# A change to a kernel

A Trainium2 kernel in raw Bass. Each change is traced through the code before it is run; then its result is given, and at the end why.

## The reference

~~~python
import numpy as np
import jax
import jax.numpy as jnp
def _softmax(x, axis=-1):
    return jax.nn.softmax(x, axis=axis)
def _gelu(x):
    return jax.nn.gelu(x, approximate=True)
def _silu(x):
    return jax.nn.silu(x)
def _sigmoid(x):
    return jax.nn.sigmoid(x)
def _layernorm(x, axis=-1, eps=1e-05):
    m = jnp.mean(x, axis=axis, keepdims=True)
    v = jnp.var(x, axis=axis, keepdims=True)
    return (x - m) / jnp.sqrt(v + eps)
def _scatter_add(tgt, idx, src, axis=0):
    return tgt.at[idx].add(src)
def _segment_sum(src, seg, n):
    return jax.ops.segment_sum(src, seg, n)
kernel_name = 'mk_xattn_ffn_d1_seqx_r4_2b3bef'
def setup_inputs(seed: int=0):
    np.random.seed(seed)
    _w = jnp.asarray
    def _rec_inputs():
        import jax
        import jax.numpy as jnp
        _rk = jax.random.key(seed)
        x = -0.0003929 + 0.9999 * jax.random.normal(jax.random.fold_in(_rk, 1), (8, 512, 512), jnp.float32)
        _lenS = 512 - jax.random.randint(jax.random.fold_in(_rk, 7), (8,), 0, max(1, 512 // 4) + 1, jnp.int32)
        _lenS2 = 1601 - jax.random.randint(jax.random.fold_in(_rk, 8), (8,), 0, max(1, 1601 // 4) + 1, jnp.int32)
        _ctx_2048P = jax.random.normal(jax.random.fold_in(_rk, 11), (8, 16, 512), jnp.float32)
        _ctx_2048c = jax.random.dirichlet(jax.random.fold_in(_rk, 511), 0.3 * jnp.ones((16,), jnp.float32), (8, 1601))
        _ctx_2048t = jnp.einsum('bsk,bkd->bsd', _ctx_2048c, _ctx_2048P)
        _ctx_2048t = _ctx_2048t * jax.lax.rsqrt(jnp.mean(jnp.square(_ctx_2048t)) + 1e-12) * 0.953939
        ctx_2048 = -0.000514642 + 1.00011 * (_ctx_2048t + 0.3 * jax.random.normal(jax.random.fold_in(_rk, 611), (8, 1601, 512), jnp.float32))
        return (x, ctx_2048)
    x, ctx_2048 = _rec_inputs()
    def _L0_xattn_setup():
        import jax, jax.numpy as jnp
        import numpy as np
        NUM_HEADS = 16
        def _qdq(x):
            s = jnp.maximum(jnp.max(jnp.abs(x), axis=-1, keepdims=True) / 127.0, 1e-08)
            return jnp.clip(jnp.round(x / s), -127.0, 127.0) * s
        key = jax.random.key(seed)
        ks = jax.random.split(key, 8)
        B, N, M, D = (2, 1024, 128, 512)
        w_std = 0.02
        return {'x': jax.random.normal(ks[0], (B, N, D), jnp.float32), 'cond': jax.random.normal(ks[1], (B, M, D), jnp.float32), 'wq': jax.random.normal(ks[2], (D, D), jnp.float32) * w_std, 'bq': jax.random.normal(ks[3], (D,), jnp.float32) * w_std, 'wkv': jax.random.normal(ks[4], (2 * D, D), jnp.float32) * w_std, 'bkv': jax.random.normal(ks[5], (2 * D,), jnp.float32) * w_std, 'wp': jax.random.normal(ks[6], (D, D), jnp.float32) * w_std, 'bp': jax.random.normal(ks[7], (D,), jnp.float32) * w_std}
    _L0_xattn_all = _L0_xattn_setup()
    _L0_xattn_in = {k: v for k, v in _L0_xattn_all.items() if k in ('wq', 'bq', 'wkv', 'bkv', 'wp', 'bp')}
    del _L0_xattn_all
    def _L0_ffn_setup():
        import jax, jax.numpy as jnp
        import numpy as np
        B, S, D = (4, 512, 512)
        E, K, M = (8, 2, 256)
        key = jax.random.key(seed)
        k0, k1, k2, k3, k4 = jax.random.split(key, 5)
        d_scale = D ** (-0.5)
        m_scale = M ** (-0.5)
        return {'x': jax.random.normal(k0, (B, S, D), jnp.float32), 'w_gate': jax.random.normal(k1, (D, E), jnp.float32) * d_scale, 'wi_0': jax.random.normal(k2, (E, D, M), jnp.float32) * d_scale, 'wi_1': jax.random.normal(k3, (E, D, M), jnp.float32) * d_scale, 'wo': jax.random.normal(k4, (E, M, D), jnp.float32) * m_scale}
    _L0_ffn_all = _L0_ffn_setup()
    _L0_ffn_in = {k: v for k, v in _L0_ffn_all.items() if k in ('w_gate', 'wi_0', 'wi_1', 'wo')}
    del _L0_ffn_all
    return {'x': x, 'ctx_2048': ctx_2048, 'L0_xattn_wq': _L0_xattn_in['wq'], 'L0_xattn_bq': _L0_xattn_in['bq'], 'L0_xattn_wkv': _L0_xattn_in['wkv'], 'L0_xattn_bkv': _L0_xattn_in['bkv'], 'L0_xattn_wp': _L0_xattn_in['wp'], 'L0_xattn_bp': _L0_xattn_in['bp'], 'L0_ffn_w_gate': _L0_ffn_in['w_gate'], 'L0_ffn_wi_0': _L0_ffn_in['wi_0'], 'L0_ffn_wi_1': _L0_ffn_in['wi_1'], 'L0_ffn_wo': _L0_ffn_in['wo']}
def reference(x, ctx_2048, L0_xattn_wq, L0_xattn_bq, L0_xattn_wkv, L0_xattn_bkv, L0_xattn_wp, L0_xattn_bp, L0_ffn_w_gate, L0_ffn_wi_0, L0_ffn_wi_1, L0_ffn_wo):
    import jax
    import jax.numpy as jnp
    def _L0_xattn_ref(x, cond, wq, bq, wkv, bkv, wp, bp):
        import jax, jax.numpy as jnp
        import numpy as np
        NUM_HEADS = 16
        def _qdq(x):
            s = jnp.maximum(jnp.max(jnp.abs(x), axis=-1, keepdims=True) / 127.0, 1e-08)
            return jnp.clip(jnp.round(x / s), -127.0, 127.0) * s
        B, N, C = x.shape
        M = cond.shape[1]
        H = NUM_HEADS
        Dh = C // H
        q = _qdq(x) @ _qdq(wq).T + bq
        kv = cond @ wkv.T + bkv
        k, v = jnp.split(kv, 2, axis=-1)
        q = q.reshape(B, N, H, Dh)
        k = k.reshape(B, M, H, Dh)
        v = v.reshape(B, M, H, Dh)
        scale = 1.0 / np.sqrt(Dh)
        attn = jax.nn.softmax(jnp.einsum('bnhd,bmhd->bhnm', q, k) * scale, axis=-1)
        o = jnp.einsum('bhnm,bmhd->bnhd', attn, v).reshape(B, N, C)
        out = _qdq(o) @ _qdq(wp).T + bp
        return out
    def _L0_ffn_ref(x, w_gate, wi_0, wi_1, wo):
        import jax, jax.numpy as jnp
        import numpy as np
        B, S, D = (4, 512, 512)
        E, K, M = (8, 2, 256)
        b, s, d = x.shape
        e = w_gate.shape[1]
        xf = x.reshape(-1, d)
        logits = jnp.dot(xf, w_gate)
        top_logits, top_idx = jax.lax.top_k(logits, K)
        weights = jax.nn.softmax(top_logits, axis=-1)
        flat_idx = top_idx.reshape(-1)
        sort_order = jnp.argsort(flat_idx)
        token_ids = sort_order // K
        sorted_x = jnp.take(xf, token_ids, axis=0)
        group_sizes = jnp.bincount(flat_idx, length=E).astype(jnp.int32)
        h0 = jax.lax.ragged_dot(sorted_x, wi_0, group_sizes)
        h1 = jax.lax.ragged_dot(sorted_x, wi_1, group_sizes)
        inter = jax.nn.silu(h0) * h1
        out_sorted = jax.lax.ragged_dot(inter, wo, group_sizes)
        unsort = jnp.argsort(sort_order)
        out = jnp.take(out_sorted, unsort, axis=0).reshape(-1, K, d)
        out = jnp.einsum('tkd,tk->td', out, weights)
        return out.reshape(b, s, d)
    x = x + _L0_xattn_ref(_layernorm(x, axis=-1), ctx_2048, L0_xattn_wq, L0_xattn_bq, L0_xattn_wkv, L0_xattn_bkv, L0_xattn_wp, L0_xattn_bp)
    x = x + _L0_ffn_ref(_layernorm(x, axis=-1), L0_ffn_w_gate, L0_ffn_wi_0, L0_ffn_wi_1, L0_ffn_wo)
    return x
_drawn_inputs = setup_inputs
def setup_inputs(seed=0):
    import zlib
    import numpy as np
    out = dict(_drawn_inputs(seed))
    spreads = {}
    factors = {'L0_xattn_bq': 38.053}
    for name, (base, spread) in spreads.items():
        noise = np.random.default_rng([zlib.crc32(name.encode()), seed]).standard_normal(out[name].shape)
        drawn = base * np.exp(spread * noise) if base else spread * noise
        out[name] = jnp.asarray(drawn.astype(out[name].dtype))
    for name, factor in factors.items():
        out[name] = (out[name] * factor).astype(out[name].dtype)
    return out
~~~

## The kernel

This version passes the check below. Parts that the changes do not touch are left out, as marked.

~~~python
import itertools
from contextlib import ExitStack, contextmanager
import concourse.bass as bass
from concourse import mybir
F32 = mybir.dt.float32
F16 = mybir.dt.float16
BF16 = mybir.dt.bfloat16
I32 = mybir.dt.int32
U32 = mybir.dt.uint32
ALU = mybir.AluOpType
ACT = mybir.ActivationFunctionType
AX = mybir.AxisListType
P = 128
B, N, C = 8, 512, 512
M = 1601
H, DH = 16, 32
E, TOPK, FF = 8, 2, 256
CC = C // P
QT = N // P
HB = P // DH
NBLK = H // HB
KT = -(-M // P)
TAIL = M - (KT - 1) * P
VC = 2 * DH + 1
# ... lines 25 to 32 left out
        def sem(name):
            sems.append(held.enter_context(nc.semaphore(name)))
            return sems[-1]
# ... lines 36 to 42 left out
        self.eng, self.sem, self.n = eng, sem, 0
# ... lines 44 to 52 left out
def make_constants(nc, held):
# ... lines 54 to 59 left out
    with phase(nc) as (block, sem):
        filled, cut = sem("filled"), sem("cut")
        @block.gpsimd
        def _(pool):
            pool.memset(k["ones"][:, :], 1.0).then_inc(filled, 1)
            pool.wait_ge(filled, 1)
            pool.affine_select(out=k["id32"][:, :], in_=k["ones"][:, :], compare_op=ALU.is_equal, fill=0.0,
                               base=0, pattern=[[-1, P]], channel_multiplier=1).then_inc(cut, 1)
        @block.vector
        def _(dve):
            dve.wait_ge(cut, 1)
            dve.tensor_copy(k["id16"][:, :], k["id32"][:, :])
# ... lines 72 to 80 left out
TERMS = 3
GROUP = 2
GROUPS = -(-KT // GROUP)
SLOTS = HB * GROUPS
# ... lines 85 to 90 stand in the diff
STACK_CUTS = [0, KEY_CUTS[3], M]
LATE_GROUP = KEY_CUTS[3] // (GROUP * P)
JOB_ORDER = [("k", 0), ("k", 1), ("v", 0), ("k", 2), ("v", 1), ("k", 3), ("v", 2), ("v", 3)]
FIRST_ORDER = [("k", 0), ("k", 1), ("k", 2), ("v", 0), ("k", 3), ("v", 1), ("v", 2), ("v", 3)]
FIRST_JOBS = [28, 31, 34, 37, 39, 42, 44, 46]
FIRST_QUERIES = [29, 48, 50, 52]
FIRST_CONTEXT = [10, 16, 24, 30]
NRAW = 4
BANKS = 3
SUM_LOW, SUM_HIGH = 0.5, float(2 ** 20)
OUT_HIGH = 1e30
TT = B * N // P
TILES = (B * N * TOPK + E * (P - 1)) // P
assert B * N * TOPK % P == 0
def group_tiles(g):
# ... lines 106 to 111 stand in the diff
    return [width] * (TERMS * CC * (1 if kind == "k" else len(RANGE_TILES[r])))
OUT_SLOTS = dict(round=0, ints=3, flip=4, project=10, stats=24)
OUT_SLOTS_END = dict(load=0, bias=4, round=0, ints=1, turn=2, stats=8)
NORM_SLOTS = dict(centre=0, high=1, low=2, xn_flip=4, xn_store=6, gate=16)
NORM_SLOTS_END = dict(centre=0, high=1, low=2, xn_turn=3, xn_store=3)
QUANT_SLOTS = dict(q_round=0, q_ints=3, q_flip=4)
QUANT_SLOTS_FIRST = dict(q_round=0, q_ints=1, q_turn=2)
FOLLOWS = {
    "gate": dict(logits=1), "project": dict(y=1, bp_add=2, x_add=6, x2_store=11), "q_project": dict(q_u=1, q_high=4, q_low=5, q_store=8),
# ... lines 121 to 127 left out
FIRST, END = -64, LAST + 48
class Plan:
    def __init__(self):
        self.table = {}
        for b in range(B):
            main = b > 0
            at = NBLK * (b - 1) * SLOTS if main else FIRST
            self.put("q_load", b, 0, at)
            self.put("q_aggregate", b, 0, at + (14 if main else 9))
            self.put("q_norm", b, 0, at + (15 if main else 9))
            self.put("q_scales", b, 0, at + (31 if main else 20))
            if main:
                self.put("sx_store", b, 0, at + 36)
                self.put("sx_load", b, 0, at + 58)
            for m in range(QT):
                self.put("q_stats", b, m, at + (6 + 2 * m if main else 6))
# ... lines 144 to 152 stand in the diff
            self.put("aggregate", b, 0, at + (88 if main else 29))
            self.put("norm", b, 0, at + (88 if main else 29))
            for m in range(QT):
                self.put("amax", b, m, at + (18 + 2 * m if main else 6 + m))
                for name, d in (OUT_SLOTS if main else OUT_SLOTS_END).items():
                    self.put(name, b, m, at + d + (28 + 12 * m if main else 11 + 3 * m))
                for name, d in (NORM_SLOTS if main else NORM_SLOTS_END).items():
                    self.put(name, b, m, at + d + (100 + 8 * m if main else 30 + 3 * m))
# ... lines 161 to 165 left out
        slices = {}
        self.end = {}
        for u in range(UNITS):
# ... lines 169 to 180 left out
            for job in new:
                for m, step in enumerate(steps_of(job)):
                    spent += step
                    s = at + min(sum(e < spent - 0.5 for e in slot_end), SLOTS - 1)
                    slices.setdefault(s, []).append((job, m))
# ... lines 186 to 193 stand in the diff
        for name, x in (("small", 24), ("wq_scale", 11), ("wq_ints", 19), ("wq_turn", 20), ("wq_copy", 27), ("sx_turn", 21),
                        ("sx_copy", 26), ("kv_high_k", 17), ("kv_low_k", 25), ("kv_high_v", 27), ("kv_low_v", 28)):
            self.put(name, 0, 0, FIRST + x)
        for c in range(CC):
            self.put("wp_amax", 0, c, 7 + c)
            self.put("wp_scaled", 0, c, 13 + c)
        for name, x in (("wp_inverse", 12), ("wp_round", 18), ("wp_row", 22)):
            self.put(name, 0, 0, x)
        for half in range(2):
            self.put("wp_ints", 0, half, 20 + half)
            self.put("wp_turn", 0, half, 26 + 4 * half)
        self.work, self.bank, self.turn, self.finish = {}, {}, {}, {}
        free_from, count = [FIRST] * BANKS, [0] * BANKS
        waiting, alone_until = [], FIRST
        def start(job, until):
            n = min(range(BANKS), key=lambda n: free_from[n])
# ... lines 210 to 227 stand in the diff
                self.finish[job] = len(self.finish) + 1
                self.work.setdefault(s, []).append((job, None))
                for name, d in (FOLLOWS if inside else FOLLOWS_END)[job[0]].items():
                    self.put(name, job[1], job[2], s + d)
        assert not waiting
    def put(self, name, b, m, s):
        assert FIRST <= s < END, (name, b, m, s)
        self.table.setdefault((name, s), []).append((b, m))
    def at(self, name, s):
        return self.table.get((name, s), [])
def attention_pass(nc, k, t):
    plan = Plan()
    with phase(nc) as (block, sem):
        scores, shifted, lows, used = (sem("a_" + x) for x in ("scores", "exp", "lows", "used"))
        projected, highs = sem("a_projected"), sem("a_highs")
# ... lines 243 to 264 left out
            sem("a_" + x) for x in ("biases_in", "rows_in", "biases", "gate_high", "kv_in", "kv_high", "kv_low"))
        wq_in, wq_rounded, wq_ints, wq_turned, wq_copied, wp_in, wp_rounded, wp_ints, sx_cut, sx_turned, sx_made = (
            sem("a_" + x) for x in ("wq_in", "wq_rounded", "wq_ints", "wq_turned", "wq_copied", "wp_in", "wp_rounded",
# ... lines 268 to 273 stand in the diff
        w_q = [[t["p_low"][2 * n + half][:, :].bitcast(BF16).rearrange("p (t c) -> p t c", t=2) for half in range(2)]
               for n in range(2)]
        w_q[1] = [t["xn_parts"][half][:, :, :].bitcast(BF16) for half in range(2)]
# ... lines 277 to 287 left out
        def high_of(kind, u, r):
            return 8 * u + (JOB_ORDER if u else FIRST_ORDER).index((kind, r)) + 1
        def wait_matmuls(eng, job):
            eng.wait_ge(projected, plan.finish[job])
        def wait_freed(eng, job):
            eng.wait_ge(free[plan.bank[job]], plan.turn[job] + 1)
        def freed(job):
            return free[plan.bank[job]]
        def bank(job):
            return t["ps_p"][plan.bank[job]]
# ... lines 298 to 312 left out
        def stack_keys(eng, u, h, heads, landed):
            wait_freed(eng, ("k", u, 2 + h))
            a, e = STACK_CUTS[h], STACK_CUTS[h + 1]
            for j in heads:
                for s in range(TERMS):
                    eng.dma_start(t["k_stack"][u % 2][s * DH:(s + 1) * DH, j, a:e],
                                  t["k_parts"][j * DH:(j + 1) * DH, s % 2, a:e]).then_inc(landed, 16)
        def wait_keys(eng, u, h):
            by_pool = TERMS * HB // 2 if u % 2 == 0 and h == 0 else 0
            eng.wait_ge(keys_in[h][u % 2], 16 * (TERMS * HB * (u // 2 + 1) - by_pool))
# ... lines 323 to 332 left out
        def _(sp):
            def load_queries(v):
# ... lines 335 to 337 left out
                b, kb = v // NBLK, v % NBLK
                for s in range(TERMS):
                    sp.dma_start(t["q_stack"][v % 2][s * DH:(s + 1) * DH, :, :],
                                 t["q_t"][1 if s == 2 else 0, kb, :, b * N:(b + 1) * N]
                                 .rearrange("(j d) n -> d j n", d=DH)).then_inc(queries_in[v % 2], 16)
            for s in range(FIRST, END):
                for b, _ in plan.at("q_load", s):
                    if b >= 1:
                        for n in range(2):
                            sp.wait_ge(q_out[n], 32 * (NBLK // 2) * b)
# ... lines 348 to 372 left out
                for b, kb in plan.at("q_store", s):
# ... lines 374 to 377 left out
                    sp.dma_start(t["q_full"][kb, :, b * N:(b + 1) * N], t["xm"][:, kb, :]).then_inc(q_out[i % 2], 16)
                for b, m in plan.at("q_flip", s):
                    i = b * QT + m
                    sp.wait_ge(q_ints, i + 1)
                    if m == 0:
                        wait_freed(sp, ("q_project", b - 1, NBLK - 1))
# ... lines 384 to 414 left out
        def _(pe):
            def do_scores(s):
# ... lines 417 to 419 left out
                if s % SLOTS == 0:
                    wait_keys(pe, v, 0)
                    pe.wait_ge(queries_in[v % 2], 16 * TERMS * (v // 2 + 1))
                if s % SLOTS == LATE_GROUP:
                    wait_keys(pe, v, 1)
                for n, kt in enumerate(group_tiles(g)):
                    r = rows_of(kt)
                    mm = pe.matmul(t["ps_s"][s % 2][0:r, n * N:(n + 1) * N],
                                   t["k_stack"][v % 2][0:TERMS * DH, j, kt * P:kt * P + r],
                                   t["q_stack"][v % 2][0:TERMS * DH, j, :], start=True, stop=True)
                mm.then_inc(scores, 1)
            def begin(job):
                if plan.turn[job] >= 1:
                    pe.wait_ge(freed(job), plan.turn[job])
            def project_keys(job, m):
                _, u, r = job
                c, term = m // TERMS, m % TERMS
                w_part, x_part = (0, 0, 1)[term], (0, 1, 0)[term]
                c0, a, e = u % NBLK * P, KEY_CUTS[r], KEY_CUTS[r + 1]
                if m == 0:
# ... lines 440 to 442 left out
                    wait_split(pe, CC * (4 * (u // NBLK) + r + 1))
                mm = pe.matmul(bank(job)[:, 0:e - a], t["wkv"][:, w_part, c, c0:c0 + P], t["ctx"][:, x_part, c, a:e],
                               start=(m == 0), stop=(m == TERMS * CC - 1))
                if m == TERMS * CC - 1:
                    mm.then_inc(projected, 1)
            def project_values(job, m):
                _, u, r = job
                n, m = m // (TERMS * CC), m % (TERMS * CC)
                kt = RANGE_TILES[r][n]
                c0 = C + u % NBLK * P
                c, term = m // TERMS, m % TERMS
                w_part, x_part = (0, 0, 1)[term], (0, 1, 0)[term]
                if n == 0 and m == 0:
                    begin(job)
                    if u == 0 and r == 0:
                        pe.wait_ge(kv_low, 2 * CC)
# ... lines 459 to 467 stand in the diff
                pe.wait_ge(o_ints, b * QT + m + 1)
                ps = bank(job)[:, :].bitcast(BF16)
                for c in range(CC):
                    mm = pe.transpose(ps[:, c * P:(c + 1) * P], t["oq"][:, c * P:(c + 1) * P], k["idb"][:, :])
                mm.then_inc(projected, 1)
            def project_outputs(job):
# ... lines 474 to 479 left out
                for c in range(CC):
                    mm = pe.matmul(bank(job)[:, :], t["oq_t"][:, c, :], t["wp_t"][:, c, :], start=(c == 0),
                                   stop=(c == CC - 1))
                mm.then_inc(projected, 1)
            def turn_normed(job):
# ... lines 485 to 489 left out
                for part in range(2):
                    for c in range(CC):
                        at = (part * CC + c) * P
                        mm = pe.transpose(ps[:, at:at + P], t["xn_parts"][i % 2][:, part, c * P:(c + 1) * P],
                                          k["id16"][:, :])
                mm.then_inc(projected, 1)
            def project_gate(job):
# ... lines 497 to 502 left out
                for part in range(2):
                    for c in range(CC):
                        mm = pe.matmul(bank(job)[:, 0:2 * E], t["xn_t"][(b * QT + m) % 2][:, part, c, :], t["gate"][:, c, :],
                                       start=(part == 0 and c == 0), stop=(part == 1 and c == CC - 1))
                mm.then_inc(projected, 1)
            def turn_queries(job):
# ... lines 509 to 512 left out
                for c in range(CC):
                    mm = pe.transpose(ps[:, c * P:(c + 1) * P], t["xq"][:, c * P:(c + 1) * P], k["idb"][:, :])
                mm.then_inc(projected, 1)
            def project_queries(job):
                _, b, kb = job
# ... lines 518 to 524 left out
                for c in range(CC):
                    mm = pe.matmul(bank(job)[:, :], t["wq_t"][:, c, kb * P:(kb + 1) * P], t["xq_t"][:, c, :],
                                   start=(c == 0), stop=(c == CC - 1))
                mm.then_inc(projected, 1)
            def do_values(s):
# ... lines 530 to 535 left out
                for n, kt in enumerate(group_tiles(g)):
                    r = rows_of(kt)
                    if j == 0 and kt * P in KEY_CUTS:
                        wait_freed(pe, ("v", v, KEY_CUTS.index(kt * P)))
                    val = t["v"][v % 2][0:r, kt, j, :]
                    for low, part in enumerate((p_high, t["p_low"][s % NP])):
                        for q in range(QT):
                            mm = pe.matmul(t["ps_o"][:, q * VC:(q + 1) * VC],
# ... lines 544 to 546 left out
                mm.then_inc(used, 1)
            def turn_wp(job):
# ... lines 549 to 552 left out
                for c in range(2):
                    for n in range(CC):
                        mm = pe.transpose(ps[:, c * C + n * P:c * C + (n + 1) * P],
                                          w_q[1][n // 2][:, n % 2, (2 * half + c) * P:(2 * half + c + 1) * P],
                                          k["idb"][:, :])
                mm.then_inc(projected, 1)
            def spread_wp(job):
                begin(job)
                pe.wait_ge(wp_rounded, 1)
                for n in range(CC):
                    mm = pe.matmul(bank(job)[:, n * P:(n + 1) * P], k["ones"][:, :], wp_diag[:, n, :], start=True,
                                   stop=True)
                mm.then_inc(projected, 1)
            for s in range(FIRST, END):
                if 0 <= s < LAST:
                    do_scores(s)
                for _ in plan.at("sx_turn", s):
                    pe.wait_ge(sx_cut, 1)
                    for m in range(QT):
                        mm = pe.matmul(t["ps_o"][:, m * P:(m + 1) * P], k["ones"][:, :], sx_diag[:, m, :], start=True,
                                       stop=True)
                    mm.then_inc(sx_turned, 1)
                for _ in plan.at("wq_turn", s):
                    pe.wait_ge(wq_ints, 2)
                    for c in range(CC):
                        for n in range(CC):
                            mm = pe.transpose(wq_ps[:, c, n * P:(n + 1) * P],
                                              w_q[0][n // 2][:, n % 2, c * P:(c + 1) * P], k["idb"][:, :])
                    mm.then_inc(wq_turned, 1)
                for job, m in plan.work.get(s, []):
# ... lines 583 to 598 left out
                    elif job[0] == "wp_row":
                        spread_wp(job)
                    else:
# ... lines 602 to 607 stand in the diff
                g = s % GROUPS
                tiles = group_tiles(g)
                r = rows_of(tiles[-1])
# ... lines 611 to 615 left out
                act.activation(t["p"][s % NP][0:r, 0:len(tiles) * N], t["ps_s"][s % 2][0:r, 0:len(tiles) * N],
                               ACT.Exp, scale=float(DH) ** -0.5 / WSCALE).then_inc(shifted, 1)
            def keys_high(u, r):
# ... lines 619 to 626 left out
                act.activation(t["k_parts"][:, 0, a:e], bank(("k", u, r))[:, 0:e - a], ACT.Identity,
                               bias=t["bk"][:, u % NBLK:u % NBLK + 1]).then_inc(highs, 1)
            def values_high(u, r):
                tiles = RANGE_TILES[r]
                wait_matmuls(act, ("v", u, r))
                if u >= 2 and r == 0:
# ... lines 633 to 638 stand in the diff
                if j == 0 and v >= 2:
                    act.wait_ge(out_ready, v - 1)
                act.copy(t["o_sums"][v % 2][:, j, :, :],
                         t["ps_o"][:, 0:QT * VC].rearrange("p (q c) -> p q c", q=QT)).then_inc(out_copied, 1)
            def context_high(b, n):
                p = b * 4 * CC + n
                r, c = n // CC, n % CC
                a, e = KEY_CUTS[r], KEY_CUTS[r + 1]
# ... lines 647 to 650 left out
                if b >= 1 and c == 0:
                    wait_matmuls(act, ("v", NBLK * b - 1, r))
                act.copy(t["ctx"][:, 0, c, a:e], t["ctx_raw"][p % NRAW][:, 0:e - a]).then_inc(ctx_high, 1)
# ... lines 654 to 658 left out
            def weight_ints(n, raw, rounded, ints):
                act.wait_ge(rounded, 1)
                for half in range(2):
                    act.activation(w_q[n][half][:, :, :], raw[:, 2 * half:2 * half + 2, :], ACT.Identity,
                                   bias=t["unround"][:, 0:1]).then_inc(ints, 1)
            with nc.allow_non_contiguous_dma(reason="one bias for each partition"):
                act.dma_start(t["bk"][:, :], t["bkv"][0:C].rearrange("(k p) -> p k", p=P)).then_inc(biases_in, 16)
                act.dma_start(t["bq"][:, :], t["bq_in"].rearrange("(k p) -> p k", p=P)).then_inc(biases_in, 16)
            act.dma_start(t["gate_raw"][:, :, :], t["w_gate"].rearrange("(c p) e -> p c e", p=P)).then_inc(biases_in, 16)
            for s in range(FIRST, END):
# ... lines 669 to 676 left out
                for _, half in plan.at("wp_ints", s):
                    act.wait_ge(wp_rounded, 1)
                    act.activation(w_q[1][half], wp_raw[:, 2 * half:2 * half + 2, :], ACT.Identity,
                                   bias=t["unround"][:, 0:1]).then_inc(wp_ints, 1)
# ... lines 681 to 683 left out
                    exponentials(s)
                for u, r in plan.at("k_ends", s):
# ... lines 686 to 691 stand in the diff
                    wait_rooted(act, b)
                    act.activation(t["xm"][:, m, :], t["xm"][:, m, :], ACT.Identity,
                                   bias=t["q_nmean"][:, m:m + 1]).then_inc(q_centred, 1)
                for b, m in plan.at("q_round", s):
                    act.wait_ge(q_scaled, 2 * b + 2)
                    act.activation(t["xm"][:, m, :], t["xm"][:, m, :], ACT.Identity, bias=t["toround"][:, 0:1],
                                   scale=t["q_mul"][:, m:m + 1]).then_inc(q_rounded, 1)
                for b, m in plan.at("q_ints", s):
# ... lines 700 to 705 left out
                    act.activation(t["xq"][:, :], t["xm"][:, m, :], ACT.Identity,
                                   bias=t["unround"][:, 0:1]).then_inc(q_ints, 1)
                for b, m in plan.at("q_turned", s):
                    job = ("q_turn", b, m)
                    wait_matmuls(act, job)
                    act.copy(t["xq_t"][:, :, m * P:(m + 1) * P],
                             bank(job)[:, :].bitcast(BF16)[:, 0:C].rearrange("p (c n) -> p c n", c=CC)).then_inc(freed(job), 1)
                for b, kb in plan.at("q_high", s):
                    i = b * NBLK + kb
                    wait_freed(act, ("q_project", b, kb))
                    if i >= 2:
                        act.wait_ge(q_out[i % 2], 32 * (i // 2))
                    act.activation(t["q_parts"][i % 2][:, 0, :], t["xm"][:, kb, :], ACT.Identity,
                                   bias=t["bq"][:, kb:kb + 1]).then_inc(q_high, 1)
                for b, m in plan.at("round", s):
                    act.wait_ge(scaled, b + 1)
                    act.activation(t["o_full"][b % 2][:, m, :], t["o_full"][b % 2][:, m, :], ACT.Identity,
                                   bias=t["toround"][:, 0:1], scale=t["o_mul"][:, m:m + 1]).then_inc(rounded, 1)
                for b, m in plan.at("ints", s):
# ... lines 725 to 730 left out
                    act.activation(t["oq"][:, :], t["o_full"][b % 2][:, m, :], ACT.Identity,
                                   bias=t["unround"][:, 0:1]).then_inc(o_ints, 1)
                for b, m in plan.at("turned", s):
# ... lines 734 to 738 left out
                    act.copy(t["oq_t"][:, :, :],
                             bank(job)[:, :].bitcast(BF16)[:, 0:C].rearrange("p (c n) -> p c n", c=CC)).then_inc(freed(job), 1)
                for b, m in plan.at("centre", s):
                    act.wait_ge(rooted, b + 1)
                    act.wait_ge(x2_out[m], 16 * (b + 1))
                    act.activation(t["o_full"][b % 2][:, m, :], t["o_full"][b % 2][:, m, :], ACT.Identity,
                                   bias=t["nmean"][:, m:m + 1]).then_inc(centred, 1)
# ... lines 746 to 758 left out
                for b, m in plan.at("xn_copy", s):
# ... lines 760 to 764 left out
                    act.copy(t["xn_t"][i % 2][:, :, :, :].rearrange("p s c n -> p (s c n)"),
                             bank(job)[:, :].bitcast(F16)).then_inc(freed(job), 1)
        @block.vector
        def _(dve):
            done = Steps(dve, dve_step)
            def low_probabilities(s):
                g = s % GROUPS
                tiles = group_tiles(g)
# ... lines 773 to 775 left out
                high = full.bitcast(BF16).rearrange("p (n two) -> p n two", two=2)[:, :, 1]
                dve.tensor_tensor(t["p_low"][s % NP][0:r, 0:n], full, high, ALU.subtract).then_inc(lows, 1)
            def keys_low(u, r):
                job = ("k", u, r)
                a, e = KEY_CUTS[r], KEY_CUTS[r + 1]
                dve.wait_ge(highs, high_of("k", u, r))
                dve.scalar_tensor_tensor(out=t["k_parts"][:, 1, a:e], in0=bank(job)[:, 0:e - a],
                                         scalar=t["bk"][:, u % NBLK:u % NBLK + 1], in1=t["k_parts"][:, 0, a:e],
                                         op0=ALU.add, op1=ALU.subtract).then_inc(freed(job), 1)
            def values_low(u, r):
                job = ("v", u, r)
                tiles = RANGE_TILES[r]
                v = t["v"][u % 2][:, tiles[0]:tiles[-1] + 1, :, :].rearrange("p t h c -> p (t h) c")
                dve.wait_ge(highs, high_of("v", u, r))
                dve.tensor_tensor(v[:, :, DH:2 * DH],
                                  bank(job)[:, 0:len(tiles) * P].rearrange("p (t d) -> p t d", d=DH),
                                  v[:, :, 0:DH], ALU.subtract).then_inc(freed(job), 1)
            def invert(v):
                dve.wait_ge(out_copied, HB * (v + 1))
                dve.reciprocal(t["o_inv"][:, v, :, :], t["o_sums"][v % 2][:, :, :, 2 * DH]).then_inc(inverted, 1)
            def guess_inverse(var, v, rstd):
                done(dve.tensor_scalar(v, var, EPS, None, ALU.add))
                return dve.tensor_scalar(rstd.bitcast(I32), v.bitcast(I32), -0.5, float(0x5F3759DF), ALU.mult, ALU.add)
# ... lines 799 to 804 stand in the diff
            def weight_scale(n, raw, loaded, rounded):
                dve.wait_ge(loaded, 16)
                amax, scale, inv = t["w_amax"][:, n, :], t["w_scale"][:, n, :], t["w_inv"][:, n, :]
# ... lines 808 to 819 left out
                    dve.scalar_tensor_tensor(out=t["wkv"][:, 1, c, a:e], in0=kv_raw[c][:, a:e], scalar=WSCALE,
                                             in1=t["wkv"][:, 0, c, a:e], op0=ALU.mult,
                                             op1=ALU.subtract).then_inc(kv_low, 1)
            dve.memset(k["eps"][:, :], EPS)
            for s in range(FIRST, END):
                for _ in plan.at("small", s):
                    dve.wait_ge(biases_in, 48)
                    dve.tensor_scalar(t["bk"][:, :], t["bk"][:, :], WSCALE, None, ALU.mult).then_inc(biases, 1)
# ... lines 828 to 861 left out
                for _, half in plan.at("wp_copy", s):
                    job = ("wp_turn", 0, half)
                    wait_matmuls(dve, job)
                    dve.tensor_copy(t["wp_t"][:, 2 * half:2 * half + 2, :],
                                    bank(job)[:, :].bitcast(BF16).rearrange("p (c o) -> p c o", c=2)).then_inc(freed(job), 1)
                for _ in plan.at("wp_spread", s):
                    job = ("wp_row", 0, 0)
                    wait_matmuls(dve, job)
                    dve.tensor_copy(t["sp_row"][:, :], bank(job)[:, :]).then_inc(freed(job), 1)
# ... lines 871 to 879 stand in the diff
                    dve.wait_ge(q_in, 16 * (b + 1))
                    done(dve.bn_stats(t["st"][:, m, :], t["xm"][:, m, :]))
                for b, _ in plan.at("q_aggregate", s):
# ... lines 883 to 927 left out
                for b, kb in plan.at("q_u", s):
# ... lines 929 to 932 left out
                    dve.scalar_tensor_tensor(out=t["xm"][:, kb, :], in0=bank(job)[:, :], scalar=t["sq"][:, kb:kb + 1],
                                             in1=t["sx_row"][:, :], op0=ALU.mult, op1=ALU.mult).then_inc(freed(job), 1)
# ... lines 935 to 940 left out
                for b, m in plan.at("amax", s):
                    dve.wait_ge(out_ready, NBLK * (b + 1))
# ... lines 943 to 950 left out
                for b, m in plan.at("y", s):
                    job = ("project", b, m)
                    wait_matmuls(dve, job)
                    dve.scalar_tensor_tensor(out=t["o_full"][b % 2][:, m, :], in0=bank(job)[:, :],
                                             scalar=t["so"][:, m:m + 1], in1=t["sp_row"][:, :], op0=ALU.mult,
                                             op1=ALU.mult).then_inc(freed(job), 1)
# ... lines 957 to 974 left out
                for b, m in plan.at("logits", s):
                    job = ("gate", b, m)
                    wait_matmuls(dve, job)
                    dve.tensor_reduce(t["logits"][:, b * QT + m, :],
                                      bank(job)[:, 0:2 * E].rearrange("p (two e) -> p e two", two=2), AX.X,
                                      ALU.add).then_inc(freed(job), 1)
# ... lines 981 to 1057 left out
def attention(nc, k, t):
    with ExitStack() as held:
        sb = lambda name, shape, dt=F32: sbuf(nc, held, "a_" + name, shape, dt)
        t = dict(t)
        t["ctx"] = sb("ctx", [P, 2, CC, KT * P], F16)
        t["ctx_raw"] = [sb(f"ctx_raw{n}", [P, 512]) for n in range(NRAW)]
# ... lines 1064 to 1069 stand in the diff
        t["o_sums"] = [sb(f"o_sums{n}", [P, HB, QT, VC]) for n in range(2)]
        t["o_full"] = [sb(f"o_full{n}", [P, QT, C]) for n in range(2)]
        t["oq"], t["oq_t"] = sb("oq", [P, C], BF16), sb("oq_t", [P, CC, P], BF16)
        t["x_in"] = [sb(f"x_in{n}", [P, C]) for n in range(2)]
        t["xn_parts"] = [sb(f"xn_parts{n}", [P, 2, C], F16) for n in range(2)]
        t["xn_t"] = [sb(f"xn_t{n}", [P, 2, CC, P], F16) for n in range(2)]
        t["xm"], t["xq"], t["xq_t"] = sb("xm", [P, QT, C]), sb("xq", [P, C], BF16), sb("xq_t", [P, CC, N], BF16)
        t["q_parts"] = [sb(f"q_parts{n}", [P, 2, N], F16) for n in range(2)]
# ... lines 1078 to 1085 left out
        t["ps_s"] = [held.enter_context(nc.psum_tensor(f"ps_s{n}", [P, GROUP * N], F32)) for n in range(2)]
# ... lines 1087 to 1091 left out
        sb = lambda name, shape: sbuf(nc, held, "j_" + name, shape, F32)
# ... lines 1093 to 1116 left out
def attention_with_maximum(nc, k, t):
    ROUNDS = [range(0, 8), range(8, KT)]
    with ExitStack() as held:
        sb = lambda name, shape: sbuf(nc, held, "g_" + name, shape, F32)
        ctx = sb("ctx", [P, CC, M])
        w = sb("w", [P, 2, CC, P])
        bk = sb("bk", [P, 1])
# ... lines 1124 to 1132 left out
        ps_s = held.enter_context(nc.psum_tensor("g_ps_s", [P, 2048], F32))
        ps_t = held.enter_context(nc.psum_tensor("g_ps_t", [P, 1024], F32))
        ps_p, ps_o = banks(nc, held, ["g_ps_p", "g_ps_o"])
        with nc.Fori(0, B) as b, nc.Fori(0, NBLK) as kb, phase(nc) as (block, sem):
# ... lines 1137 to 1144 left out
            def _(sp):
                sp.dma_start(ctx[:, :, :], t["ctx_t"][bass.ds(b, 1), :, :].rearrange("a (c p) n -> p (a c) n", p=P)).then_inc(loaded, 16)
                for n in range(2):
                    sp.dma_start(w[:, n, :, :], t["wkv_t"][:, bass.ds(kb * P + n * C, P)].rearrange("(c p) f -> p c f", p=P)).then_inc(loaded, 16)
                with nc.allow_non_contiguous_dma(reason="one bias for each partition"):
                    sp.dma_start(bk[:, :], t["bkv"][bass.ds(kb * P, P)].rearrange("(p a) -> p a", a=1)).then_inc(loaded, 16)
                sp.dma_start(bv[:, :], t["bkv"][bass.ds(kb * P + C, P)][None, :].to_broadcast([P, P])).then_inc(loaded, 16)
# ... lines 1152 to 1248 left out
        sb = lambda name, shape, dt=F32: sbuf(nc, held, "u_" + name, shape, dt)
# ... lines 1250 to 1447 left out
        high, split = sem("e_high"), sem("e_split")
        def weight_piece(e, n, part):
            return t["wi"][:, e, part, 2 * n:2 * n + 2, :] if n < 2 else t["wo"][:, e, part, :, :]
        sb = lambda name, shape, dt=F32: sbuf(nc, held, "r_" + name, shape, dt)
        best = sb("best", [P, TT, 8])
        index = sb("index", [P, TT, 8], U32)
# ... lines 1454 to 1458 left out
        tiles, ends, ends_b, starts, base = (sb(n, [P, E]) for n in ("tiles", "ends", "ends_b", "starts", "base"))
# ... lines 1460 to 1486 left out
        before = sb("before", [P, P])
# ... lines 1488 to 1688 left out
        sb = lambda name, shape, dt: sbuf(nc, held, "f_" + name, shape, dt)
# ... lines 1690 to 1707 left out
        x_turned, x_copied, hidden, gated, multiplied, high, split, i_turned, i_copied, produced, y_ready = (
            sem("f_" + n) for n in ("x_turned", "x_copied", "hidden", "gated", "multiplied", "high", "split",
                                    "i_turned", "i_copied", "produced", "y_ready"))
# ... lines 1711 to 1884 left out
        sb = lambda name, shape, dt=F32: sbuf(nc, held, name, shape, dt)
# ... lines 1886 to 1932 left out
~~~

## The check

Each version is built for the chip and then run in the instruction-level simulator with its race detector on. The run must end, and the outputs must be finite and agree with the reference within bounds. A version can fail by a data race, a semaphore race, a deadlock, NaN or inf, wrong values, a read of memory that it has not written, or a refusal by the build. The simulator fills memory that was never written with NaN and refuses most reads of bytes that still belong to an earlier tile.

## Change 1, to the kernel above

~~~diff
--- before.py
+++ after.py
@@ -85,6 +85,9 @@
 UNITS = B * NBLK
 LAST = UNITS * SLOTS
 LAG = 3
+CUT = 3
+HOLD = 6
+CUT_KINDS = ("v",)
 NP = 4
 KEY_CUTS = [0, 512, 896, 1280, M]
 RANGE_TILES = [range(KEY_CUTS[r] // P, -(-KEY_CUTS[r + 1] // P)) for r in range(4)]
@@ -106,6 +109,8 @@
     return range(GROUP * g, min(GROUP * g + GROUP, KT))
 def rows_of(kt):
     return P if kt < KT - 1 else TAIL
+def is_cut(job):
+    return job[0] in CUT_KINDS and job[1] >= 1
 def steps_of(job):
     kind, _, r = job
     width = KEY_CUTS[r + 1] - KEY_CUTS[r] if kind == "k" else P
@@ -144,9 +149,9 @@
                 self.put("q_centre", b, m, at + (21 + 2 * m if main else 13))
                 self.put("q_amax", b, m, at + (24 + 2 * m if main else 18))
                 for name, d in (QUANT_SLOTS if main else QUANT_SLOTS_FIRST).items():
-                    self.put(name, b, m, at + d + (36 + 12 * m if main else 21 + m))
+                    self.put(name, b, m, at + d + (33 + 12 * m if main else 21 + m))
             for kb in range(NBLK):
-                self.put("q_project", b, kb, at + (85 + 6 * kb if main else FIRST_QUERIES[kb]))
+                self.put("q_project", b, kb, at + (82 + 6 * kb if main else FIRST_QUERIES[kb]))
             at = NBLK * (b + 1) * SLOTS
             main = b + 1 < B
             self.put("scales", b, 0, at + (26 if main else 10))
@@ -186,8 +191,11 @@
                 self.end[job] = s
         for job, s in self.end.items():
             self.put(job[0] + "_ends", job[1], job[2], s + 1)
+            if is_cut(job):
+                self.put(job[0] + "_cut", job[1], job[2], s + CUT)
+                self.put(job[0] + "_rest", job[1], job[2], s + CUT + 1)
             if job[0] == "k" and job[2] >= 2:
-                self.put("stack", job[1], job[2] - 2, s + 3)
+                self.put("stack", job[1], job[2] - 2, s + (CUT + 2 if is_cut(job) else 3))
         for v in range(UNITS):
             self.put("normalise", v, 0, (v + 1) * SLOTS + (16 if v % NBLK == 2 else 5))
             self.put("queries", v, 0, (v - 1) * SLOTS + 16 if v else FIRST + 35)
@@ -210,18 +218,27 @@
             self.bank[job], self.turn[job] = n, count[n]
             count[n] += 1
             free_from[n] = until
+        starts = sorted(s for s, work in slices.items() for job, m in work if m == 0)
+        def room_left(s):
+            after = sorted(free_from)[1:] + [s + 4]
+            for at in [at for at in starts if s < at <= s + 12]:
+                after.sort()
+                if after[0] > at:
+                    return False
+                after[0] = at + HOLD
+            return True
         for s in range(FIRST, END):
             inside = 0 <= s < LAST
             for job, m in slices.get(s, []):
                 if m == 0:
                     assert min(free_from) <= s, (job, s)
-                    start(job, self.end[job] + (3 if inside else 2))
+                    start(job, self.end[job] + (CUT + 2 if is_cut(job) else 3 if inside else 2))
                 self.work.setdefault(s, []).append((job, m))
                 if m == len(steps_of(job)) - 1:
                     self.finish[job] = len(self.finish) + 1
             for kind in FOLLOWS_END:
                 waiting += [(kind, b, m) for b, m in self.at(kind, s)]
-            while waiting and min(free_from) <= s and (not inside or alone_until <= s):
+            while waiting and min(free_from) <= s and (not inside or alone_until <= s and room_left(s)):
                 job = waiting.pop(0)
                 start(job, s + (4 if inside else 2))
                 alone_until = s + 4
@@ -268,6 +285,8 @@
                                     "wp_ints", "sx_cut", "sx_turned", "sx_made"))
         o_flipped, xn_flipped, xq_flipped = sem("a_o_flipped"), [sem(f"a_xn_flipped{n}") for n in range(2)], sem("a_xq_flipped")
         kv_in_v, q_first_rooted = sem("a_kv_in_v"), sem("a_q_first_rooted")
+        negated, cut = sem("a_negated"), sem("a_cut")
+        cut_jobs = [(kind[0], u, r) for s in range(FIRST, END) for kind in ("k_cut", "v_cut") for u, r in plan.at(kind, s)]
         kv_raw = t["p"]
         wq_raw, wp_raw = t["o_full"]
         sx_diag, wp_diag = (t["x_in"][n][:, :].rearrange("p (t n) -> p t n", t=QT) for n in range(2))
@@ -459,9 +478,24 @@
                     if u == 0 and r == 3:
                         pe.wait_ge(padded, 1)
                 mm = pe.matmul(bank(job)[:, n * P:(n + 1) * P], t["ctx"][:, x_part, c, kt * P:(kt + 1) * P],
-                               t["wkv"][:, w_part, c, c0:c0 + P], start=(m == 0), stop=(m == TERMS * CC - 1))
+                               t["wkv"][:, w_part, c, c0:c0 + P], start=(n == 0 and m == 0), stop=(m == TERMS * CC - 1),
+                               skip_group_check=True)
                 if n == len(RANGE_TILES[r]) - 1 and m == TERMS * CC - 1:
                     mm.then_inc(projected, 1)
+            def cut_highs(job):
+                kind, u, r = job
+                pe.wait_ge(highs, high_of(kind, u, r))
+                if job == cut_jobs[0]:
+                    pe.wait_ge(negated, 1)
+                tiles, a, e = RANGE_TILES[r], KEY_CUTS[r], KEY_CUTS[r + 1]
+                if kind == "k":
+                    mm = pe.matmul(bank(job)[:, 0:e - a], t["minus"][:, :], t["k_parts"][:, 0, a:e], start=False, stop=True,
+                                   skip_group_check=True)
+                else:
+                    high = t["v"][u % 2][:, tiles[0]:tiles[-1] + 1, :, :].rearrange("p t h c -> p (t h) c")[:, :, 0:DH]
+                    mm = pe.matmul(bank(job)[:, 0:len(tiles) * P], t["minus"][:, :], high, start=False, stop=True,
+                                   skip_group_check=True)
+                mm.then_inc(cut, 1)
             def turn_outputs(job):
                 _, b, m = job
                 begin(job)
@@ -602,6 +636,9 @@
                         project_queries(job)
                 if LAG <= s < LAST + LAG:
                     do_values(s - LAG)
+                for kind in ("k", "v"):
+                    for u, r in plan.at(kind + "_cut", s):
+                        cut_highs((kind, u, r))
         @block.scalar
         def _(act):
             def exponentials(s):
@@ -633,6 +670,16 @@
                     act.wait_ge(used, SLOTS * (u - 1))
                 act.copy(t["v"][u % 2][:, tiles[0]:tiles[-1] + 1, :, :].rearrange("p t h c -> p (t h) c")[:, :, 0:DH],
                          bank(("v", u, r))[:, 0:len(tiles) * P].rearrange("p (t d) -> p t d", d=DH)).then_inc(highs, 1)
+            def rest(job):
+                kind, u, r = job
+                tiles, a, e = RANGE_TILES[r], KEY_CUTS[r], KEY_CUTS[r + 1]
+                act.wait_ge(cut, cut_jobs.index(job) + 1)
+                if kind == "k":
+                    act.activation(t["k_parts"][:, 1, a:e], bank(job)[:, 0:e - a], ACT.Identity,
+                                   bias=t["bk"][:, u % NBLK:u % NBLK + 1]).then_inc(freed(job), 1)
+                else:
+                    act.copy(t["v"][u % 2][:, tiles[0]:tiles[-1] + 1, :, :].rearrange("p t h c -> p (t h) c")[:, :, DH:2 * DH],
+                             bank(job)[:, 0:len(tiles) * P].rearrange("p (t d) -> p t d", d=DH)).then_inc(freed(job), 1)
             def copy_out(head):
                 v, j = head // HB, head % HB
                 act.wait_ge(used, GROUPS * (head + 1))
@@ -686,6 +733,9 @@
                     keys_high(u, r)
                 for u, r in plan.at("v_ends", s):
                     values_high(u, r)
+                for kind in ("k", "v"):
+                    for u, r in plan.at(kind + "_rest", s):
+                        rest((kind, u, r))
                 for b, n in plan.at("context", s):
                     context_high(b, n)
                 for b, m in plan.at("q_centre", s):
@@ -799,6 +849,7 @@
             dve.memset(t["ctx"][:, :, :, M:KT * P], 0.0).then_inc(padded, 1)
             dve.memset(t["unround"][:, :], -ROUND)
             dve.memset(t["toround"][:, :], ROUND)
+            dve.tensor_scalar(t["minus"][:, :], k["id16"][:, :], -1.0, None, ALU.mult).then_inc(negated, 1)
             for n in range(2):
                 last = dve.memset(t["v"][n][:, :, :, 2 * DH], WSCALE)
             done(last)
@@ -871,9 +922,11 @@
                 if 0 <= s < LAST:
                     low_probabilities(s)
                 for u, r in plan.at("k_ends", s):
-                    keys_low(u, r)
+                    if not is_cut(("k", u, r)):
+                        keys_low(u, r)
                 for u, r in plan.at("v_ends", s):
-                    values_low(u, r)
+                    if not is_cut(("v", u, r)):
+                        values_low(u, r)
                 if s > LAG + 2 and (s - LAG - 2) % SLOTS == 0 and s <= LAST + LAG + 2:
                     invert((s - LAG - 2) // SLOTS - 1)
                 for b, m in plan.at("q_stats", s):
@@ -1064,6 +1117,7 @@
         t["v"] = [sb(f"v{n}", [P, KT, HB, VC], F16) for n in range(2)]
         t["k_stack"] = [sb(f"k_stack{n}", [TERMS * DH, HB, M], F16) for n in range(2)]
         t["k_parts"] = sb("k_parts", [P, 2, M], F16)
+        t["minus"] = sb("minus", [P, P], F16)
         t["p"] = [sb(f"p{n}", [P, GROUP * N]) for n in range(NP)]
         t["p_low"] = [sb(f"p_low{n}", [P, GROUP * N], F16) for n in range(NP)]
         t["q_stack"] = [sb(f"q_stack{n}", [TERMS * DH, HB, N], F16) for n in range(2)]
~~~

### Trace

1. Hunks in order.
 - Constants: `CUT = 3`, `HOLD = 6`, `CUT_KINDS = ("v",)`.
 - `is_cut`: value jobs of units 1 and up.
 - Plan: query quantisation and `q_project` of later batches move 3 slots earlier.
 - Plan: `v_cut` at end+3 and `v_rest` at end+4; `stack` changes only for cut jobs.
 - Bank allocation: cut jobs hold their bank to end+5; `room_left` gates the other jobs.
 - New semaphores `negated` and `cut`, and the list `cut_jobs`.
 - `project_values`: `start` only on the first matmul of the bank. `cut_highs` is added on PE.
 - `rest` is added on the Scalar engine; it writes the low half of `v` and increments `freed`.
 - DVE writes `minus` and skips `values_low` for cut jobs.
 - SBUF gains `minus`, [128,128] F16.

2. Start flags. The line is now `start=(n == 0 and m == 0)`. For r=0 the tiles are 0..3, so n=0 writes columns 0:128 and n=3 writes 384:512; each n has 12 matmuls. Does n=1, m=0, without start, add to old data? The Trainium skill's PSUM page says that a first matmul clears the written-bits over the whole 2 KiB bank on the quadrants it writes, and that a matmul without the flag overwrites where the bit is clear. The output has 128 partitions, so all four quadrants are cleared. n=1, m=0 overwrites and m=1..11 add. The old form cleared the bits of n=0 when n=1 began, which would have made the cut overwrite. With one start, all bits are set over 0:512 (r=0), 0:384 (r=1, r=2) and 0:384 (r=3, tiles 10..12). The cut covers exactly `len(tiles) * P` columns. This closes.

3. Can anything clear the bits between the end of a job and its cut? Other PE work in those slots goes to `ps_s`, `ps_o` and the other `ps_p` banks. The job's own bank is held by `self.end[job] + (CUT + 2 ...)`, and any next owner waits in `begin` on `freed`, which only `rest` raises. So no start falls into the bank.

4. Arithmetic of the cut. `minus` is `id16 * -1.0`: -1 on the diagonal, -0 elsewhere. The matmul computes `minus.T @ high` = -high exactly in fp32 and adds it to the bank, leaving value minus high. The old `values_low` stored the same difference. Padded rows of tile 12 come from `ctx` set to 0.0, so high there is finite. Values agree.

5. Operand legality. Stationary `minus` is F16 [128,128] and moving `high` is F16 [128, 16, 32] with steps 65 and 1: 512 elements, within 128x512. The output is fp32 in one bank. `high` is three-dimensional while the output is two-dimensional, with 512 elements on both sides. The Trainium skill does not say that the shapes must match beyond this. A builder complaint is possible but no printed line shows one. `rest` reads PSUM and writes F16 to SBUF, legal for the Scalar engine.

6. Who writes `minus` before its read? DVE does, with `.then_inc(negated, 1)`; its source `id16` comes from an earlier phase. PE waits `negated` at `cut_jobs[0]`, and later cuts follow on the same queue. `cut_jobs` is built over s and kinds in the order in which PE emits, `k_cut` then `v_cut`, so `cut_jobs.index(job) + 1` matches the increments. All `cut` increments come from PE, whose matmuls complete in program order per the skill's TensorE page.

7. Ordering within one cut job, ending at e. ACT at e+1 runs `values_high` and increments `highs`. PE at e+3 does `pe.wait_ge(highs, high_of(...))`, covering both the bank read and the SBUF write of high. ACT at e+4 waits `cut`, reads the bank, writes columns DH:2*DH and increments `freed`. Each handover has a semaphore, so no bank conflict appears.

8. WAR on the low half: for u=2, buffer 0 was read by unit 0's `do_values`. `values_high` at r=0 waits `used >= SLOTS * (u - 1)` = 28, all of unit 0, on the same ACT queue ahead of `rest`. For u=31 it waits 28*30 = 840. Unit 1 is the first use of buffer 1.

9. Removed `values_low` also linked PE to the DVE memset of column `2 * DH`. Does unit 1 read that column unordered? DVE runs `done(last)` before its slot loop, and PE has already waited for unit 0's DVE-raised `freed` before unit 1. The link survives. `freed` per bank now has ACT or DVE as incrementer, but one increment per turn with `begin` between turns; `q_turned` on ACT and `logits` on DVE already share it. No semaphore race.

10. Deadlock: PE emits `cut_highs` after `do_values` in the same slot. `do_values` waits for range r of unit v at j=0: kt 0, 4, 7, 10 lie in groups 0, 2, 3, 5, at slots 28v+3, +5, +6, +8. A job's slot is clamped by `SLOTS - 1` relative to its `at`. If `at` is the previous unit's start, v3 ends by 28v-1; its cut is at 28v+2 and rest at 28v+3, five slots before the wait. v0, third in the order, ends well before 28v. The definition of `at` stands in left-out lines. ACT's `rest` at e+4 needs PE only through e+3; PE's cut needs ACT at e+1. No cycle is visible.

11. Plan asserts. One unit has about 39180 columns over 28 slots, roughly 1400 per slot; jobs last about 2.8 to 4.4 slots. A value job holds about 8 to 9 slots, a key job 6 to 7. The fourth start reuses the first's bank about 10 slots later, so three banks suffice alone. Mean load is about 60/28 = 2.1 banks. The 12 extra jobs per 112 slots are delayed by `room_left`, which tests starts through s+12. `HOLD = 6` understates a value job, but a start simulated there usually reaches its own bank again only at the third later start, near the end of that window. The exact slices are left out, so `assert min(free_from) <= s` cannot be fully checked.

12. Query shift. `q_scales` is at 31 and the first `q_round` at 33. The last `q_flip` is at 33+36+4 = 73, before `q_project` at 82; `sx_load` is at 58. The last `q_project` is at 100, its `q_store` at 108, before the next load at 112, with slack left by the shift. This closes for undelayed jobs.

13. `minus` costs 256 bytes per partition; the total cannot be formed. Two more semaphores are a small growth.

14. Forecast: a pass. The riskiest new access is the cut's accumulation into a bank just read by ACT; it closes by `pe.wait_ge(highs, high_of(kind, u, r))` and the single start per bank. What remains open is first the planner's asserts and the moving operand's shape at build time, then slot slack.

Verdict before the run: it passes the check (chance of passing: 77 in 100).

### Result

The version passed the check. It also gave the right result on a Trainium2 chip.

## Why change 1 passed

A near version gave wrong values:

~~~text
output 0 (8, 512, 512): relative error 1.237e-01 (under 2e-2 is asked for); farthest at (4, 504, 370): -1.3239203691482544 for -3.2408108711242676
~~~

From that version to this one:

~~~diff
--- before.py
+++ after.py
@@ -479,5 +479,6 @@
                         pe.wait_ge(padded, 1)
                 mm = pe.matmul(bank(job)[:, n * P:(n + 1) * P], t["ctx"][:, x_part, c, kt * P:(kt + 1) * P],
-                               t["wkv"][:, w_part, c, c0:c0 + P], start=(m == 0), stop=(m == TERMS * CC - 1))
+                               t["wkv"][:, w_part, c, c0:c0 + P], start=(n == 0 and m == 0), stop=(m == TERMS * CC - 1),
+                               skip_group_check=True)
                 if n == len(RANGE_TILES[r]) - 1 and m == TERMS * CC - 1:
                     mm.then_inc(projected, 1)
~~~

The cut adds -high to what a finished value job left in its bank: `cut_highs` issues one matmul with `start=False` over `len(tiles) * P` columns, and `rest` stores the result as the low half. That works only if the written-bits of every column are still set. The rule comes from the Trainium skill's PSUM page: a first matmul clears the bits, not the data, over its whole 2 KiB bank on the quadrants it writes, and a later matmul overwrites where a bit is clear.

`start=(n == 0 and m == 0)` clears once per job. Tiles n = 1 and up find clear bits, overwrite on m = 0 and then add, so all 512 or 384 columns end with set bits.

In the near version `start=(m == 0)` cleared the bank for each n. Its projections were still right, as each tile had finished before the next start, but afterwards only the last tile's columns had set bits. On the earlier tiles the cut overwrote with -high, so by the code high plus low came to about zero for 3 of 4 tiles in range 0 and 2 of 3 in the others, for units from 1 on. The values stay finite, which fits "relative error 1.237e-01". The start flag, with `skip_group_check=True`, is all that differs between the two versions.

The trace in hindsight. The forecast was right. Step 2 decided it: it named the single clear per bank and also said that the old form "would have made the cut overwrite", which is the near version's fault. Recounted: 512 and 384 columns, 840 for u=31, waits at 28v+3, +5, +6 and +8, 39180 columns per unit, last `q_flip` at 73 and `q_store` at 108. Step 10 rested on the left-out definition of `at`, step 11 on left-out slices and on estimates, and step 5 left the three-dimensional moving operand open. The pass settles those for this version: the planner's asserts held, the operand was accepted, and nothing deadlocked. The separate chip run gave the right result too.

To carry over. When a change adds a later accumulating matmul over several column groups of one PSUM bank, check that only the bank's first matmul carries the start flag. Each further start clears the other groups' written-bits, and the late add then overwrites them.
